# A change to a kernel

A Trainium2 kernel in raw Bass. Each change is traced through the code before it is run; then its result is given, and at the end why.

## The inputs

From the reference program:

~~~python
kernel_name = 'mk_prb_d1_jaxref_r8_6d0ed6'
~~~

The reference program's inputs, by name, type and shape:

~~~text
L0_attn_data: float32 [2, 1024, 512]
L0_attn_weight: float32 [512, 512]
L0_attn_mask: int32 [512, 512]
L0_ffn_w_gate: float32 [1376, 512]
L0_ffn_w_up: float32 [1376, 512]
L0_ffn_w_down: float32 [512, 1376]
L0_ffn_mlp_output_scale: float32 [512]
L0_ffn_lr_A: float32 [512, 64]
L0_ffn_lr_B: float32 [64, 512]
L0_ffn_up_reorder_index: int32 [512]
L0_ffn_down_reorder_index: int32 [1376]
~~~

## The kernel

This version passes the check below. Parts that the changes do not touch are left out, as marked.

~~~python
from contextlib import ExitStack
import concourse.bass as bass
from concourse import mybir
F32 = mybir.dt.float32
F16 = mybir.dt.float16
I32 = mybir.dt.int32
U32 = mybir.dt.uint32
ALU = mybir.AluOpType
ACT = mybir.ActivationFunctionType
AX = mybir.AxisListType
RMAX = bass.bass_isa.ReduceOp.max
P = 128
BLOCK = 16
SELECT = 128
MASK_BLOCK = 32
EPS = 1e-5
TOP = 448.0
LEVEL = 6.0
TINY = 1e-12
XS = 256.0
EXPONENT = 0x7F800000
HALF_BIT = 0x00400000
STEP = 2.0 ** 22
FLOOR = 1.5 * STEP
W1_TOP = 1024.0
LOW_CLIP = TINY * LEVEL
HIGH_CLIP = TOP * LEVEL
def blocks(ap):
    return ap.rearrange("p (b j) -> p b j", j=BLOCK)
def positive(n):
    return not isinstance(n, int) or n > 0
def spread(ap, nb):
    return ap.unsqueeze(2).broadcast_to([P, nb, BLOCK])
def ffn_kernel(nc, x, w_attn, mask, w_gate, w_up, w_down, out_scale, lr_a, lr_b, up_index, down_index, out,
               wdt_dram, acc_dram):
    bsz, q_len, D = x.shape
    T = bsz * q_len
    F = w_gate.shape[0]
    R = lr_a.shape[1]
    NT = T // P
    KT = D // P
    FT = -(-F // P)
    FL = F - (FT - 1) * P
    FP = FT * P
    NW = 2 * FT
    QX = D - SELECT
    QH = F - SELECT
    NBX = QX // BLOCK
    NBH = QH // BLOCK
    NBF = F // BLOCK
    CH = [(c, min(512, F - c)) for c in range(0, F, 512)]
    CT = [-(-n // P) for _, n in CH]
    CJ = [2 * sum(CT[:c]) for c in range(3)]
    TILES = [(m, sum(CT[:c]) + f) for c in range(3) for m in range(2) for f in range(CT[c])]
    GROUPS = [(g, min(4, FT - g)) for g in range(0, FT, 4)]
    NA = NT // 2
    assert NT == 16 and D == 512 and CT == [4, 4, 3] and len(GROUPS) == 3
    x_rows = x.rearrange("a s d -> (a s) d")
    out_rows = out.rearrange("a s d -> (a s) d").rearrange("(t p) d -> t p d", p=P)
    with ExitStack() as ctx:
        def sb(name, shape, dt):
            return ctx.enter_context(nc.sbuf_tensor(name, shape, dt))
        def sem(name):
            return ctx.enter_context(nc.semaphore(name))
        RH = sb("RH", [P, NT * F], F32)
        RW = sb("RW", [P, KT * NW * P], F32)
        RX = sb("RX", [P, NT * D], F32)
        RD = sb("RD", [P, FT * D], F32)
        hc = [RH[:, NT * at:NT * (at + n)].rearrange("p (t f) -> p t f", t=NT) for at, n in CH]
        x_raw = RH[:, 0:NT * D].rearrange("p (t d) -> p t d", t=NT)
        w_raw = RH[:, NT * D:(NT + NW) * D].rearrange("p (j d) -> p j d", j=NW)
        spare = [RH[:, (NT + NW + n) * D:(NT + NW + n + 1) * D] for n in range(4)]
        ws = spare[0:2]
        wth = [a.bitcast(F16).rearrange("p (s d) -> p s d", s=2) for a in spare[2:4]]
        assert (NT + NW + 4) * D <= NT * F
        side = RH[:, NT * D:NT * D + 3 * D]
        wq = [RW[:, D * CJ[c]:D * (CJ[c] + 2 * CT[c])].bitcast(F16).rearrange("p (s k n) -> p s k n", s=2, k=KT)
              for c in range(3)]
        at = 0
        def scratch(n):
            nonlocal at
            at += n
            return RW[:, at - n:at]
# ... lines 84 to 92 left out
        msum = scratch(2 * KT * D // MASK_BLOCK).rearrange("p (s b) -> p s b", s=2)
        assert at <= D * CJ[2]
        at = D * CJ[2]
        w1 = scratch(KT * D).bitcast(F16).rearrange("p (s k n) -> p s k n", s=2, k=KT)
        xs = [scratch(D) for _ in range(2)]
        assert at <= KT * NW * P
        at = 0
        ba, bz, bq = [None] * 2, [None] * 2, [None] * 2
        for p in range(2):
            ba[p], bz[p] = scratch(FP), scratch(FP)
            if p == 0:
                bq[p] = scratch(FP)
        assert at <= D * CJ[2]
        at = D * CJ[2]
        bq[1] = scratch(FP)
        xt = RX[:, :].bitcast(F16).rearrange("p (t s d) -> p t s d", t=NT, s=2)
# ... lines 109 to 119 left out
        qz = [sb(f"qz{p}", [P, QX], F32) for p in range(2)] + [side[:, D:D + QX]]
        qd = [sb(f"qd{p}", [P, D], F32) for p in range(2)] + [side[:, 2 * D:3 * D]]
        small = [sb(f"small{p}", [P, 3, NBH if p < 2 else NBX], F32) for p in range(3)]
        hb = sb("hb", [P, NT, NBF], F32)
        ones32 = hb[:, :, :].rearrange("p t b -> p (t b)")[:, 0:P]
        mv = sb("mv", [P, NT, 2], F32)
        rs = sb("rs", [P, 4, NT], F32)
        amx = sb("amx", [P, NT], F32)
        wmx = sb("wmx", [P, NW], F32)
        winv = sb("winv", [P, NW], F32)
        osc = sb("osc", [P, KT], F32)
        osn = sb("osn", [P, KT], F32)
        kd = sb("kd", [P, 2, KT], F32)
        sc = sb("sc", [P, 56], F32)
        ps = ctx.enter_context(nc.psum_tensor("ps", [P, 8, 512], F32))
        flat = ps[:, :, :].rearrange("p b n -> p (b n)")
        names = iter(range(56))
        def scalar():
            n = next(names)
            return sc[:, n:n + 1]
# ... lines 140 to 161 left out
        s_wdg = sem("w_down_gathered")
        s_xsc, s_wsc, s_dsc, s_hsc = (sem(f"{n}_scale_ready") for n in ("x", "gate_up", "down", "h"))
        w_rows, w_T1, w_h1, w_l1 = sem("w_rows"), sem("w_turned"), sem("w_split_high"), sem("w_split_low")
        a_mm, a_acc, a_st = sem("attn_product"), sem("attn_added"), sem("attn_stored")
# ... lines 166 to 170 left out
        class Quant:
            def __init__(self, n):
                self.P = sem(f"{n}_source_ready")
                self.bmax, self.t, self.iq = (sem(f"{n}_{s}") for s in ("bmax", "clipped", "inverse"))
                self.a, self.z, self.r = (sem(f"{n}_{s}") for s in ("scaled", "exponent", "magic"))
                self.w, self.q, self.dq = (sem(f"{n}_{s}") for s in ("shifted", "level", "dequantised"))
                self.kept, self.T = sem(f"{n}_kept"), sem(f"{n}_turned_back")
                self.hi, self.lo = sem(f"{n}_high"), sem(f"{n}_low")
        QW, QT, QD, QB = Quant("w"), Quant("x"), Quant("d"), Quant("h")
# ... lines 180 to 185 left out
        def tile_of(ap, t):
            return ap[:, bass.ds(t, 1), :].rearrange("p a d -> p (a d)")
        def xhalf(t, s):
            return xt[:, bass.ds(t, 1), s, :].rearrange("p a d -> p (a d)")
        def wqtile(c, j, s):
            return wq[c][:, s, :, bass.ds((j - CJ[c]) * P, P)]
        def four(ap):
            return ap.rearrange("p (k n) -> p k n", n=P)
        @block.sync
        def _(sp):
# ... lines 196 to 214 left out
            for f in range(FT):
                n = P if f < FT - 1 else FL
                sp.wait_ge(s_wdc, f + 1)
                sp.dma_start(wdt_dram[f * P:f * P + n, :], qd[f % 2][0:n, :]).then_inc(s_wds[f % 2], 16)
            with sp.Fori(0, NT) as t:
                sp.wait_ge(a_acc, t + 1)
# ... lines 221 to 223 left out
            def load(t, p):
                sp.dma_start(accb[p], acc_dram[bass.ds(t, 1)].rearrange("a p d -> p (a d)")).then_inc(b_ld[p], 16)
            def store(t, p):
                sp.wait_ge(b_out, t + 1)
                sp.dma_start(out_rows[bass.ds(t, 1)].rearrange("a p d -> p (a d)"), outb[p]).then_inc(b_st[p], 16)
# ... lines 229 to 271 left out
        def turn(dst, src):
            return nc.tensor.transpose(dst, src, ident[:, :])
        def turn4(dst, src):
            for k in range(KT):
                m = turn(dst[:, k * P:(k + 1) * P], src[:, k * P:(k + 1) * P])
            return m
        def three(dst, lh, ll, rh, rl, first, last):
            nc.tensor.matmul(dst, lh, rh, start=first, stop=False)
            nc.tensor.matmul(dst, lh, rl, start=False, stop=False)
            return nc.tensor.matmul(dst, ll, rh, start=False, stop=last)
        def xcol(t, s, k):
            return xt[:, bass.ds(t, 1), s, k * P:(k + 1) * P].rearrange("p a d -> p (a d)")
        @block.tensor
        def _(pe):
            pe.wait_ge(s_pool, 8)
            def norm_T(t, p):
                pe.wait_ge(n_xs, t + 1)
                if positive(t - 1):
                    pe.wait_ge(n_lo, t - 1)
                turn4(ps[:, 5 + p, :], xs[p]).then_inc(n_xT, 1)
# ... lines 292 to 315 left out
            for f in range(FT):
                n = P if f < FT - 1 else FL
                if f < 2:
                    pe.wait_ge(s_abc, 3 + f)
                else:
                    pe.wait_ge(s_wdc, f - 1)
                for c in range(KT):
                    m = turn(ps[0:n, 5 + f % 2, c * P:(c + 1) * P], wd_raw[:, c, f * P:f * P + n])
                m.then_inc(s_wdT, 1)
            def attn(t, p):
                if positive(t - 1):
                    pe.wait_ge(a_acc, t - 1)
                for k in range(KT):
                    m = three(ps[:, 3 + p, :], xcol(t, 0, k), xcol(t, 1, k), w1[:, 0, k, :], w1[:, 1, k, :],
                              k == 0, k == KT - 1)
                m.then_inc(a_mm, 1)
            def w_turn(j, p, bank):
                pe.wait_ge(w_rows, j + 1)
                if positive(j):
                    pe.wait_ge(w_l1, j)
                turn4(ps[:, bank, :], ws[p]).then_inc(w_T1, 1)
            def w_permute(j, p, bank):
                pe.wait_ge(w_l1, j + 1)
                for s in range(2):
                    for k in range(KT):
                        m = nc.tensor.matmul(ps[:, bank, :], wth[p][:, s, k * P:(k + 1) * P], onehot[:, k, :],
                                             start=(s + k == 0), stop=(s == 1 and k == KT - 1))
                m.then_inc(QW.P, 1)
            def turn_back(Z, j, src, bank):
                pe.wait_ge(Z.dq, j + 1)
                pe.wait_ge(Z.kept, j + 1)
                if positive(j):
                    pe.wait_ge(Z.lo, j)
                turn4(ps[:, bank, :], src).then_inc(Z.T, 1)
            def x_permute(t):
                if positive(t):
                    pe.wait_ge(QT.a, t)
                    pe.wait_ge(QT.kept, t)
                for s in range(2):
                    for k in range(KT):
                        m = nc.tensor.matmul(ps[:, 0, :], xcol(t, s, k), onehot[:, k, :],
                                             start=(s + k == 0), stop=(s == 1 and k == KT - 1))
                m.then_inc(QT.P, 1)
            def gate_up(c, t, p):
                n = CH[c][1]
                u = NT * c + t
                bank = (2, 2, 0)[c] + 2 * p
                if positive(u - 1):
                    pe.wait_ge(h_mul, u - 1)
                if c == 0:
                    pe.wait_ge(QT.lo, t + 1)
                for m in range(2):
                    cols = slice(m * CT[c] * P, m * CT[c] * P + n)
                    for k in range(KT):
                        last = three(ps[:, bank + m, 0:n], xcol(t, 0, k), xcol(t, 1, k),
                                     wq[c][:, 0, k, cols], wq[c][:, 1, k, cols], k == 0, k == KT - 1)
                last.then_inc(h_mm, 1)
            pe.wait_ge(s_w1f, KT)
            pe.wait_ge(s_w1l, 1)
            attn(0, 0)
            attn(1, 1)
            with pe.Fori(0, NA // 2 - 1) as i:
                attn(2 * i + 2, 0)
                attn(2 * i + 3, 1)
            J0 = CJ[1]
            w_turn(0, 0, 2)
            pe.wait_ge(s_onehot, KT)
            w_permute(0, 0, 0)
            w_turn(1, 1, 2)
            pe.wait_ge(s_abc, KT)
            w_permute(1, 1, 7)
            w_turn(2, 0, 2)
            for j in range(J0):
                if j + 2 < J0:
                    pe.wait_ge(QW.kept, j + 1)
                    pe.wait_ge(QW.a, j + 1)
                    w_permute(j + 2, j % 2, (0, 7)[j % 2])
                turn_back(QW, j, qd[j % 2], 1)
                if j + 3 < J0:
                    w_turn(j + 3, (j + 3) % 2, 2)
                attn(NA + j, j % 2)
            pe.wait_ge(QW.a, J0)
            pe.wait_ge(QW.kept, J0)
            w_turn(J0, 0, 7)
            x_permute(0)
            pe.wait_ge(QW.lo, J0)
            turn_back(QT, 0, qd[0], 1)
            x_permute(1)
            pe.wait_ge(a_acc, NT)
            pe.wait_ge(w_l1, J0)
            pe.wait_ge(s_wdc, FT)
            def pair0(i, last=False, more=True):
                t = 2 * i
                j = i + J0
                turn_back(QT, t + 1, qd[1], 1)
                if not last:
                    x_permute(t + 2)
                w_permute(j, 0, 7)
                gate_up(0, t, 0)
                if not last:
                    turn_back(QT, t + 2, qd[0], 1)
                    x_permute(t + 3)
                turn_back(QW, j, qd[2], 6)
                pe.wait_ge(QW.a, j + 1)
                w_turn(j + 1, 0, 7)
                gate_up(0, t + 1, 1)
            pair0(0)
            with pe.Fori(1, NT // 2 - 1) as i:
                pair0(i)
            pair0(NT // 2 - 1, last=True)
            J1 = CJ[2]
            def pair1(i, w=True, more=True):
                t = 2 * i
                j = i + J1
                if w:
                    w_permute(j, 0, 7)
                gate_up(1, t, 0)
                if w:
                    turn_back(QW, j, qd[0], 6)
                    if more:
                        w_turn(j + 1, 0, 7)
                gate_up(1, t + 1, 1)
            pe.wait_ge(QW.lo, J1)
            with pe.Fori(0, NW - J1 - 1) as i:
                pair1(i)
            pair1(NW - J1 - 1, more=False)
            with pe.Fori(NW - J1, NT // 2) as i:
                pair1(i, w=False)
            pe.wait_ge(s_wdg, 16 * FT)
            pe.wait_ge(QW.lo, NW)
            pe.wait_ge(QT.lo, NT)
            def turn_groups(Z, src, t, bank):
                for g, (f0, nf) in enumerate(GROUPS):
                    for f in range(f0, f0 + nf):
                        m = turn(ps[:, bank + g, (f - f0) * P:(f - f0 + 1) * P], src[:, f * P:(f + 1) * P])
                    m.then_inc(Z.T, 1)
            for c in range(KT):
                if c:
                    pe.wait_ge(QD.lo, 3 * c)
                if c == 0:
                    pe.wait_ge(h_mul, 2 * NT)
                for f in range(FT):
                    m = turn(flat[:, 5 * 512 + f * P:5 * 512 + (f + 1) * P], wd_rows[:, f, c, :])
                m.then_inc(QD.P, 1)
                for q in range(3):
                    gate_up(2, 4 * c + q, q % 2)
                pe.wait_ge(QD.dq, c + 1)
                pe.wait_ge(QD.kept, c + 1)
                turn_groups(QD, bq[0], c, 5)
                gate_up(2, 4 * c + 3, 1)
            def down(t, p):
                pe.wait_ge(QB.lo, 3 * t + 3)
                if positive(t - 1):
                    pe.wait_ge(b_out, t - 1)
                for f in range(FT):
                    cols = slice(f * P, (f + 1) * P)
                    m = three(ps[:, p, :].rearrange("p (c d) -> p c d", c=KT), ht[:, p, 0, cols], ht[:, p, 1, cols],
                              wd[:, f, :, 0, :], wd[:, f, :, 1, :], f == 0, f == FT - 1)
                m.then_inc(b_mm, 1)
            def b_turn(t, p):
                pe.wait_ge(QB.dq, t + 1)
                pe.wait_ge(QB.kept, t + 1)
                turn_groups(QB, bq[p], t, 2 + 3 * p)
            pe.wait_ge(h_mul, 3 * NT)
            pe.wait_ge(QD.lo, 3 * KT)
            b_turn(0, 0)
            b_turn(1, 1)
            down(0, 0)
            with pe.Fori(1, NT // 2) as i:
                b_turn(2 * i, 0)
                down(2 * i - 1, 1)
                b_turn(2 * i + 1, 1)
                down(2 * i, 0)
            down(NT - 1, 1)
        class Tile:
            def __init__(self, v, Z, t, src, nb, lo, hi, k, a, z, dq, sm, bmax=None):
                self.v, self.Z, self.t, self.src, self.nb = v, Z, t, src, nb
                self.lo, self.hi, self.k, self.a, self.z, self.dq, self.sm = lo, hi, k, a, z, dq, sm
                self.n = nb * BLOCK
                self.bmax = sm[:, 0, 0:nb] if bmax is None else bmax
            def maxima(self):
                self.v.wait_ge(self.Z.P, self.t + 1)
                nc.vector.tensor_reduce(self.bmax, blocks(self.src), AX.X, ALU.max,
                                        apply_absolute_value=True).then_inc(self.Z.bmax, 1)
            def clip(self, wait=True):
                if wait:
                    self.v.wait_ge(self.Z.bmax, self.t + 1)
                nc.vector.tensor_scalar(self.sm[:, 1, 0:self.nb], self.bmax, self.lo, self.hi,
                                        ALU.max, ALU.min).then_inc(self.Z.t, 1)
            def inverse(self):
                self.v.wait_ge(self.Z.t, self.t + 1)
                nc.vector.reciprocal(self.sm[:, 2, 0:self.nb], self.sm[:, 1, 0:self.nb]).then_inc(self.Z.iq, 1)
            def scaled(self):
                self.v.wait_ge(self.Z.iq, self.t + 1)
                parts = self.src if isinstance(self.src, list) else [self.src]
                at = 0
                for s in parts:
                    n = s.shape[-1]
                    b = at // BLOCK
                    m = nc.vector.scalar_tensor_tensor(
                        out=blocks(self.a[:, at:at + n]), in0=blocks(s), scalar=LEVEL,
                        in1=spread(self.sm[:, 2, b:b + n // BLOCK], n // BLOCK), op0=ALU.mult, op1=ALU.mult)
                    at += n
                m.then_inc(self.Z.a, 1)
            def exponent(self):
                self.v.wait_ge(self.Z.a, self.t + 1)
                nc.vector.tensor_scalar(self.z[:, 0:self.n].bitcast(I32), self.a[:, 0:self.n].bitcast(I32),
                                        EXPONENT, HALF_BIT, ALU.bitwise_and, ALU.bitwise_or).then_inc(self.Z.z, 1)
            def shifted(self):
                self.v.wait_ge(self.Z.r, self.t + 1)
                n = self.n
                nc.vector.scalar_tensor_tensor(out=self.a[:, 0:n], in0=self.z[:, 0:n], scalar=FLOOR,
                                               in1=self.a[:, 0:n], op0=ALU.add, op1=ALU.add).then_inc(self.Z.w, 1)
            def level(self):
                self.v.wait_ge(self.Z.w, self.t + 1)
                n = self.n
                nc.vector.scalar_tensor_tensor(out=self.a[:, 0:n], in0=self.z[:, 0:n], scalar=FLOOR,
                                               in1=self.a[:, 0:n], op0=ALU.add, op1=ALU.subtract,
                                               reverse1=True).then_inc(self.Z.q, 1)
            def dequantised(self):
                self.v.wait_ge(self.Z.q, self.t + 1)
                n = self.n
                nc.vector.scalar_tensor_tensor(out=blocks(self.dq[:, 0:n]), in0=blocks(self.a[:, 0:n]), scalar=self.k,
                                               in1=spread(self.sm[:, 1, 0:self.nb], self.nb), op0=ALU.mult,
                                               op1=ALU.mult).then_inc(self.Z.dq, 1)
            def head(self):
                self.maxima()
                self.clip()
                self.inverse()
                self.scaled()
                self.exponent()
            def tail(self):
                self.shifted()
                self.level()
                self.dequantised()
        def magic(act, Z, t, n, z):
            act.wait_ge(Z.z, t + 1)
            nc.scalar.activation(z[:, 0:n], z[:, 0:n], ACT.Relu, bias=nfloor, scale=STEP).then_inc(Z.r, 1)
        @block.vector
        def _(v):
            V = nc.vector
            steps = [0]
            def link(ins):
                steps[0] += 1
                ins.then_inc(s_dc, 1)
                v.wait_ge(s_dc, steps[0])
            V.memset(nfloor, -FLOOR).then_inc(s_norm, 1)
            for t in range(NT):
                if t % (NT // 4) == 0:
                    v.wait_ge(s_xl[t // (NT // 4)], 16)
                last = V.bn_stats(bst[:, t, :], x_raw[:, t, :])
            link(last)
            for t in range(NT):
                last = V.bn_aggr(mv[:, t, :], bst[:, t, :])
            link(last)
            link(V.tensor_scalar(rs[:, 0, :], mv[:, :, 1], EPS, None, ALU.add))
            V.tensor_copy(rs[:, 1, :], rs[:, 0, :]).then_inc(s_var, 1)
# ... lines 573 to 580 left out
            def norm_max(t, p):
                v.wait_ge(n_xs, t + 1)
                V.tensor_reduce(amx[:, bass.ds(t, 1)], xs[p], AX.X, ALU.max, apply_absolute_value=True).then_inc(n_mx, 1)
            def norm_low(t, p):
                v.wait_ge(n_hi, t + 1)
                V.scalar_tensor_tensor(out=xhalf(t, 1), in0=ps[:, 5 + p, :], scalar=XS, in1=xhalf(t, 0),
                                       op0=ALU.mult, op1=ALU.subtract).then_inc(n_lo, 1)
# ... lines 588 to 638 left out
            def acc(t, p):
                v.wait_ge(a_mm, t + 1)
                V.scalar_tensor_tensor(out=tile_of(x_raw, t), in0=ps[:, 3 + p, :], scalar=w1s, in1=tile_of(x_raw, t),
                                       op0=ALU.mult, op1=ALU.add).then_inc(a_acc, 1)
            v.wait_ge(s_wl, 16 * NW)
            v.wait_ge(s_w1s, 1)
            def w_max(j):
                return V.tensor_reduce(wmx[:, bass.ds(j, 1)], tile_of(w_raw, j), AX.X, ALU.max, apply_absolute_value=True)
            per = NW // (NA - 1)
            for j in range(NW - per * (NA - 1)):
                w_max(per * (NA - 1) + j)
            with v.Fori(0, (NA - 2) // 2) as i:
# ... lines 651 to 654 left out
            for q in range(per):
                last = w_max(per * (NA - 2) + q)
            link(last)
            for n, m, dst in ((3, 0, awg), (4, 1, awu)):
                cols = [(CJ[c] + m * CT[c], CT[c]) for c in range(3)]
                for c, (j0, w) in enumerate(cols):
                    last = V.tensor_reduce(rs[:, m, c:c + 1], wmx[:, j0:j0 + w], AX.X, ALU.max)
                link(last)
                V.tensor_reduce(dst, rs[:, m, 0:3], AX.X, ALU.max).then_inc(s_amax[n], 1)
            acc(NA - 2, 0)
# ... lines 665 to 672 left out
            for c in range(3):
                for m, s in enumerate((tmp, tmp2)):
                    j0 = CJ[c] + m * CT[c]
                    V.tensor_copy(winv[:, j0:j0 + CT[c]], s.broadcast_to([P, CT[c]])).then_inc(s_wsc, 1)
            V.tensor_tensor(xg, sx, swg, ALU.mult).then_inc(s_xsc, 1)
# ... lines 678 to 690 left out
            def low1(j, p, bank):
                v.wait_ge(w_h1, j + 1)
                V.tensor_tensor(wth[p][:, 1, :], ps[:, bank, :], wth[p][:, 0, :], ALU.subtract).then_inc(w_l1, 1)
            def low2(c, j, bank):
                v.wait_ge(QW.hi, j + 1)
                V.tensor_tensor(wqtile(c, j, 1), four(ps[:, bank, :]), wqtile(c, j, 0), ALU.subtract).then_inc(QW.lo, 1)
            def w_tile(j, b, bank):
                return Tile(v, QW, j, ps[:, bank, 0:QX], NBX, LOW_CLIP, HIGH_CLIP, 1.0 / LEVEL, qa[b], qz[b], qd[b],
                            small[b])
            for p in range(2):
                v.wait_ge(s_wds[p], 16 * ((FT + 1 - p) // 2))
            J0 = CJ[1]
            low1(0, 0, 2)
            low1(1, 1, 2)
            w_tile(0, 0, 0).head()
            for j in range(J0):
                now = w_tile(j, j % 2, (0, 7)[j % 2])
                new = w_tile(j + 1, 1 - j % 2, (7, 0)[j % 2]) if j + 1 < J0 else None
                if new:
                    new.maxima()
                now.shifted()
                if new:
                    new.clip()
                now.level()
                if new:
                    new.inverse()
                if j >= 2:
                    v.wait_ge(QW.T, j - 1)
                now.dequantised()
                if j >= 1:
                    low2(0, j - 1, 1)
                if new:
                    new.scaled()
                if j + 2 < J0:
                    low1(j + 2, j % 2, 2)
                if new:
                    new.exponent()
                if j >= 1:
                    acc(NA + j - 1, (j - 1) % 2)
            low1(J0, 0, 7)
            low2(0, J0 - 1, 1)
            acc(NT - 1, 1)
            v.wait_ge(s_xsc, 6)
            v.wait_ge(a_st, 16 * NT)
            def x_tile(t, p):
                return Tile(v, QT, t, ps[:, 0, 0:QX], NBX, lox, hix, k6x, qa[p], qz[p], qd[p], small[p])
            def x_tail(t, p):
                if isinstance(t, int) and t < 2:
                    v.wait_ge(QW.T, J0)
                else:
                    v.wait_ge(QT.T, t - 1)
                x_tile(t, p).tail()
            def x_low(t):
                v.wait_ge(QT.hi, t + 1)
                V.tensor_tensor(xhalf(t, 1), ps[:, 1, :], xhalf(t, 0), ALU.subtract).then_inc(QT.lo, 1)
            def h_mult(c, t, p):
                n = CH[c][1]
                u = NT * c + t
                v.wait_ge(h_silu, u + 1)
                V.scalar_tensor_tensor(out=tile_of(hc[c], t), in0=ps[:, (3, 3, 1)[c] + 2 * p, 0:n], scalar=xu,
                                       in1=tile_of(hc[c], t), op0=ALU.mult, op1=ALU.mult).then_inc(h_mul, 1)
            def h_max(c, t):
                at, n = CH[c]
                v.wait_ge(h_mul, NT * c + t + 1)
                V.tensor_reduce(hb[:, bass.ds(t, 1), at // BLOCK:(at + n) // BLOCK].rearrange("p a b -> p (a b)"),
                                blocks(tile_of(hc[c], t)), AX.X, ALU.max, apply_absolute_value=True).then_inc(h_red, 1)
            def x_half(t, p, done, ahead):
                if ahead > 0:
                    x_low(t + 1)
                if ahead > 1:
                    x_tile(t + 2, p).head()
                if done:
                    h_mult(0, t - 1, 1 - p)
                if ahead > 1:
                    x_tail(t + 2, p)
                if done:
                    h_max(0, t - 1)
            def pair0(i, first=False, last=False):
                t = 2 * i
                j = i + J0
                x_half(t, 0, not first, 1 if last else 2)
                w_tile(j, 2, 7).head()
                x_half(t + 1, 1, True, 0 if last else 2)
                if positive(j - J0):
                    v.wait_ge(QW.T, j)
                w_tile(j, 2, 7).tail()
                low1(j + 1, 0, 7)
                low2(1, j, 6)
            x_tile(0, 0).head()
            x_tail(0, 0)
            x_low(0)
            x_tile(1, 1).head()
            x_tail(1, 1)
            pair0(0, first=True)
            with v.Fori(1, NT // 2 - 1) as i:
                pair0(i)
            pair0(NT // 2 - 1, last=True)
            h_mult(0, NT - 1, 1)
            h_max(0, NT - 1)
            J1 = CJ[2]
            def pair1(i, first=False, w=True, more=True):
                t = 2 * i
                j = i + J1
                if not first:
                    h_mult(1, t - 1, 1)
                if w:
                    w_tile(j, 0, 7).head()
                if not first:
                    h_max(1, t - 1)
                if w:
                    if not first:
                        v.wait_ge(QW.T, j)
                    w_tile(j, 0, 7).tail()
                h_mult(1, t, 0)
                if w and more:
                    low1(j + 1, 0, 7)
                h_max(1, t)
                if w:
                    low2(2, j, 6)
            v.wait_ge(QT.T, NT)
            pair1(0, first=True)
            with v.Fori(1, NW - J1 - 1) as i:
                pair1(i)
            pair1(NW - J1 - 1, more=False)
            with v.Fori(NW - J1, NT // 2) as i:
                pair1(i, w=False)
            h_mult(1, NT - 1, 1)
            for b in bq[0:1]:
                V.memset(b[:, F:FP], 0.0).then_inc(s_zero, 1)
            h_max(1, NT - 1)
            v.wait_ge(s_dsc, 5)
            def lows(Z, t, bank, dst):
                for g, (f0, nf) in enumerate(GROUPS):
                    v.wait_ge(Z.hi, 3 * t + g + 1)
                    hi, lo = dst(f0, nf)
                    V.tensor_tensor(lo, four(ps[:, bank + g, 0:nf * P]), hi, ALU.subtract).then_inc(Z.lo, 1)
            def h_done(t, p):
                h_mult(2, t, p)
                h_max(2, t)
            for c in range(KT):
                d = Tile(v, QD, c, flat[:, 5 * 512:5 * 512 + QH], NBH, lod, hid, kd[:, 1, c:c + 1], ba[0], bz[0], bq[0],
                         small[0])
                d.head()
                h_done(4 * c, 0)
                if c:
                    v.wait_ge(QD.T, 3 * c)
                d.tail()
                h_done(4 * c + 1, 1)
                h_done(4 * c + 2, 0)
                lows(QD, c, 5, lambda f0, nf: (wd[:, f0:f0 + nf, c, 0, :], wd[:, f0:f0 + nf, c, 1, :]))
                h_done(4 * c + 3, 1)
            v.wait_ge(h_red, 3 * NT)
            V.tensor_reduce(ah, hb[:, :, :].rearrange("p t b -> p (t b)"), AX.X, ALU.max).then_inc(s_amax[6], 1)
            V.memset(bq[1][:, F:FP], 0.0).then_inc(s_zero, 1)
            v.wait_ge(s_gmax[6], 1)
            link(V.tensor_scalar(sh, gh, 1.0 / top, TINY, ALU.mult, ALU.max))
            link(V.reciprocal(k1h, sh))
            V.tensor_scalar(loh, sh, LOW_CLIP, None, ALU.mult).then_inc(s_hsc, 1)
            V.tensor_scalar(hih, sh, HIGH_CLIP, None, ALU.mult).then_inc(s_hsc, 1)
            V.tensor_scalar(k6h, k1h, 1.0 / LEVEL, None, ALU.mult).then_inc(s_hsc, 1)
            V.tensor_tensor(sdh, sh, sdo, ALU.mult).then_inc(s_hsc, 1)
            v.wait_ge(s_hsc, 4)
            def b_tile(t, p):
                parts = [tile_of(hc[c], t)[:, 0:min(n, QH - at)] for c, (at, n) in enumerate(CH)]
                return Tile(v, QB, t, parts, NBH, loh, hih, k6h, ba[p], bz[p], bq[p], small[p],
                            bmax=hb[:, bass.ds(t, 1), 0:NBH].rearrange("p a b -> p (a b)"))
            def b_low(t, p, g):
                f0, nf = GROUPS[g]
                v.wait_ge(QB.hi, 3 * t + g + 1)
                hi, lo = (four(ht[:, p, s, f0 * P:(f0 + nf) * P]) for s in range(2))
                V.tensor_tensor(lo, four(ps[:, 2 + 3 * p + g, 0:nf * P]), hi, ALU.subtract).then_inc(QB.lo, 1)
            def result(p, i):
                v.wait_ge(b_mm, 2 * i + p + 1)
                v.wait_ge(b_ld[p], 16 * (i + 1))
                if positive(i):
                    v.wait_ge(b_st[p], 16 * i)
                V.scalar_tensor_tensor(out=outb[p], in0=ps[:, p, :], scalar=sdh, in1=accb[p],
                                       op0=ALU.mult, op1=ALU.add).then_inc(b_out, 1)
            def b_step(t, p, lows=True, res=None, last=False):
                now, new = b_tile(t, p), None if last else b_tile(t + 1, 1 - p)
                now.shifted()
                if new:
                    new.clip(wait=False)
                now.level()
                if new:
                    new.inverse()
                if positive(t - 1):
                    v.wait_ge(QB.T, 3 * (t - 1))
                now.dequantised()
# ... lines 880 to 885 left out
                if lows:
                    b_low(t - 1, 1 - p, 1)
                    b_low(t - 1, 1 - p, 2)
                if res is not None:
                    result(p, res)
            first = b_tile(0, 0)
            first.clip(wait=False)
            first.inverse()
            first.scaled()
            first.exponent()
            b_step(0, 0, lows=False)
            b_step(1, 1)
            with v.Fori(1, NT // 2 - 1) as i:
                b_step(2 * i, 0, res=i - 1)
                b_step(2 * i + 1, 1, res=i - 1)
            b_step(NT - 2, 0, res=NT // 2 - 2)
            b_step(NT - 1, 1, res=NT // 2 - 2, last=True)
            for g in range(3):
                b_low(NT - 1, 1, g)
# ... lines 905 to 907 left out
        def _(act):
            A = nc.scalar
            act.wait_ge(s_var, 1)
            A.activation(rs[:, 1, :], rs[:, 1, :], ACT.Sqrt).then_inc(s_sqrt, 1)
            def norm(t, p):
                if positive(t - 1):
                    act.wait_ge(n_xT, t - 1)
                    act.wait_ge(n_mx, t - 1)
                A.activation(xs[p], tile_of(x_raw, t), ACT.Identity, scale=rs[:, 2, bass.ds(t, 1)],
                             bias=rs[:, 3, bass.ds(t, 1)]).then_inc(n_xs, 1)
            def norm_high(t, p):
                act.wait_ge(n_xT, t + 1)
                A.activation(xhalf(t, 0), ps[:, 5 + p, :], ACT.Copy, scale=XS).then_inc(n_hi, 1)
# ... lines 921 to 937 left out
            def wd_copy(f):
                n = P if f < FT - 1 else FL
                act.wait_ge(s_wdT, f + 1)
                if f >= 2:
                    act.wait_ge(s_wds[f % 2], 16 * (f // 2))
                A.activation(qd[f % 2][0:n, :], ps[0:n, 5 + f % 2, :], ACT.Copy).then_inc(s_wdc, 1)
            wd_copy(0)
            wd_copy(1)
# ... lines 946 to 948 left out
            for f in range(2, FT):
                wd_copy(f)
            act.wait_ge(s_wsc, 6)
            for p in range(2):
                act.wait_ge(s_wds[p], 16 * ((FT + 1 - p) // 2))
            def rows(j, p, single=False):
                if positive(j - 1):
                    act.wait_ge(w_T1, j if single else j - 1)
                A.activation(ws[p], tile_of(w_raw, j), ACT.Copy, scale=winv[:, bass.ds(j, 1)]).then_inc(w_rows, 1)
            def high1(j, p, bank, single=False):
                act.wait_ge(w_T1, j + 1)
                if positive(j - 1):
                    act.wait_ge(QW.P, j if single else j - 1)
                A.activation(wth[p][:, 0, :], ps[:, bank, :], ACT.Copy).then_inc(w_h1, 1)
            def high2(c, j, bank):
                act.wait_ge(QW.T, j + 1)
                A.activation(wqtile(c, j, 0), four(ps[:, bank, :]), ACT.Copy).then_inc(QW.hi, 1)
            def kept(Z, t, dst, bank, scale, free, n):
                act.wait_ge(Z.a, t + 1)
                if positive(n):
                    act.wait_ge(free, n)
                A.activation(dst[:, QX:D], ps[:, bank, QX:D], ACT.Copy, scale=scale).then_inc(Z.kept, 1)
            J0 = CJ[1]
            rows(0, 0)
            rows(1, 1)
            high1(0, 0, 2)
            rows(2, 0)
            high1(1, 1, 2)
            kept(QW, 0, qd[0], 0, 1.0, None, 0)
            magic(act, QW, 0, QX, qz[0])
            for j in range(J0):
                if j + 3 < J0:
                    rows(j + 3, (j + 3) % 2)
                if j + 2 < J0:
                    if j == 0:
                        act.wait_ge(s_w1l, 1)
                    high1(j + 2, j % 2, 2)
                if j >= 1:
                    high2(0, j - 1, 1)
                if j + 1 < J0:
                    p = 1 - j % 2
                    kept(QW, j + 1, qd[p], (0, 7)[p], 1.0, QW.T, j)
                    magic(act, QW, j + 1, QX, qz[p])
            rows(J0, 0, single=True)
            high1(J0, 0, 7, single=True)
            high2(0, J0 - 1, 1)
            act.wait_ge(s_xsc, 6)
            act.wait_ge(a_st, 16 * NT)
            def x_kept(t, p):
                first = isinstance(t, int) and t < 2
                kept(QT, t, qd[p], 0, k1x, QW.T if first else QT.T, J0 if first else t - 1)
            def x_high(t):
                act.wait_ge(QT.T, t + 1)
                A.activation(xhalf(t, 0), ps[:, 1, :], ACT.Copy).then_inc(QT.hi, 1)
            def silu(c, t, p):
                n = CH[c][1]
                act.wait_ge(h_mm, NT * c + t + 1)
                A.activation(tile_of(hc[c], t), ps[:, (2, 2, 0)[c] + 2 * p, 0:n], ACT.Silu, scale=xg).then_inc(h_silu, 1)
            x_kept(0, 0)
            magic(act, QT, 0, QX, qz[0])
            x_high(0)
            x_kept(1, 1)
            magic(act, QT, 1, QX, qz[1])
            def x_half(t, p, done, ahead):
                if ahead > 0:
                    x_high(t + 1)
                if ahead > 1:
                    x_kept(t + 2, p)
                    magic(act, QT, t + 2, QX, qz[p])
                if done:
                    silu(0, t - 1, 1 - p)
            def w_kept(j, dst):
                kept(QW, j, dst, 7, 1.0, QW.T, j)
            def pair0(i, first=False, last=False):
                t = 2 * i
                j = i + J0
                x_half(t, 0, not first, 1 if last else 2)
                rows(j + 1, 0, single=True)
                w_kept(j, qd[2])
                magic(act, QW, j, QX, qz[2])
                x_half(t + 1, 1, True, 0 if last else 2)
                high1(j + 1, 0, 7, single=True)
                high2(1, j, 6)
            pair0(0, first=True)
            with act.Fori(1, NT // 2 - 1) as i:
                pair0(i)
            pair0(NT // 2 - 1, last=True)
            silu(0, NT - 1, 1)
            J1 = CJ[2]
            def pair1(i, first=False, w=True, more=True):
                t = 2 * i
                j = i + J1
                if not first:
                    silu(1, t - 1, 1)
                if w:
                    w_kept(j, qd[0])
                    magic(act, QW, j, QX, qz[0])
                    if more:
                        rows(j + 1, 0, single=True)
                silu(1, t, 0)
                if w:
                    if more:
                        high1(j + 1, 0, 7, single=True)
                    high2(2, j, 6)
            act.wait_ge(QT.T, NT)
            pair1(0, first=True)
            with act.Fori(1, NW - J1 - 1) as i:
                pair1(i)
            pair1(NW - J1 - 1, more=False)
            with act.Fori(NW - J1, NT // 2) as i:
                pair1(i, w=False)
            silu(1, NT - 1, 1)
            act.wait_ge(s_dsc, 5)
            for c in range(KT):
                act.wait_ge(QD.a, c + 1)
                if c:
                    act.wait_ge(QD.T, 3 * c)
                A.activation(bq[0][:, QH:F], flat[:, 5 * 512 + QH:5 * 512 + F], ACT.Copy,
                             scale=kd[:, 0, c:c + 1]).then_inc(QD.kept, 1)
                magic(act, QD, c, QH, bz[0])
                for q in range(3):
                    silu(2, 4 * c + q, q % 2)
                for g, (f0, nf) in enumerate(GROUPS):
                    act.wait_ge(QD.T, 3 * c + g + 1)
                    A.activation(wd[:, f0:f0 + nf, c, 0, :], four(ps[:, 5 + g, 0:nf * P]), ACT.Copy).then_inc(QD.hi, 1)
                silu(2, 4 * c + 3, 1)
            act.wait_ge(s_hsc, 4)
            act.wait_ge(s_zero, 2)
            def b_kept(t, p):
                if positive(t - 1):
                    act.wait_ge(QB.T, 3 * (t - 1))
                at, n = CH[2]
                A.activation(bq[p][:, QH:F], tile_of(hc[2], t)[:, QH - at:n], ACT.Copy, scale=k1h).then_inc(QB.kept, 1)
            def b_highs(t, p):
                if positive(t - 1):
                    act.wait_ge(b_mm, t - 1)
                for g, (f0, nf) in enumerate(GROUPS):
                    act.wait_ge(QB.T, 3 * t + g + 1)
                    A.activation(four(ht[:, p, 0, f0 * P:(f0 + nf) * P]), four(ps[:, 2 + 3 * p + g, 0:nf * P]),
                                 ACT.Copy).then_inc(QB.hi, 1)
            b_kept(0, 0)
            magic(act, QB, 0, QH, bz[0])
            def b_step(t, p, last=False):
                if not last:
                    b_kept(t + 1, 1 - p)
                    magic(act, QB, t + 1, QH, bz[1 - p])
                b_highs(t, p)
            b_step(0, 0)
            b_step(1, 1)
            with act.Fori(1, NT // 2 - 1) as i:
                b_step(2 * i, 0)
                b_step(2 * i + 1, 1)
            b_step(NT - 2, 0)
            b_step(NT - 1, 1, last=True)
_INS = ['L0_attn_data', 'L0_attn_weight', 'L0_attn_mask', 'L0_ffn_w_gate', 'L0_ffn_w_up', 'L0_ffn_w_down',
        'L0_ffn_mlp_output_scale', 'L0_ffn_lr_A', 'L0_ffn_lr_B', 'L0_ffn_up_reorder_index',
        'L0_ffn_down_reorder_index']
def kernel(**inputs):
    import numpy as _np
    import concourse.bacc as _bacc
    from concourse import mybir as _mybir
    from concourse.bass_utils import run_bass_kernel_spmd as _run
    nc = _bacc.Bacc("TRN2", target_bir_lowering=False, num_devices=1)
    arrays, args = {}, []
    for name in _INS:
        a = _np.ascontiguousarray(inputs[name])
        arrays[f"in_{name}_dram"] = a
        args.append(nc.dram_tensor(f"in_{name}_dram", a.shape, _mybir.dt.from_np(a.dtype), kind="ExternalInput").ap())
    shape = inputs['L0_attn_data'].shape
    width, hidden = inputs['L0_ffn_w_down'].shape
    tiles = shape[0] * shape[1] // 128
    args.append(nc.dram_tensor("out_0_dram", shape, _mybir.dt.float32, kind="ExternalOutput").ap())
    args.append(nc.dram_tensor("w_down_turned_dram", (hidden, width), _mybir.dt.float32, kind="Internal").ap())
    args.append(nc.dram_tensor("acc_dram", (tiles, 128, width), _mybir.dt.float32, kind="Internal").ap())
# ... lines 1123 to 1126 left out
~~~

## The check

Each version is built for the chip and then run in the instruction-level simulator with its race detector on. The run must end, and the outputs must be finite and agree with the reference within bounds. A version can fail by a data race, a semaphore race, a deadlock, NaN or inf, wrong values, a read of memory that it has not written, or a refusal by the build. The simulator fills memory that was never written with NaN and refuses most reads of bytes that still belong to an earlier tile.

## Change 1, to the kernel above

~~~diff
--- before.py
+++ after.py
@@ -404,7 +404,7 @@
             pe.wait_ge(a_acc, NT)
             pe.wait_ge(w_l1, J0)
             pe.wait_ge(s_wdc, FT)
-            def pair0(i, last=False, more=True):
+            def pair0(i, last=False):
                 t = 2 * i
                 j = i + J0
                 turn_back(QT, t + 1, qd[1], 1)
@@ -415,10 +415,10 @@
                 if not last:
                     turn_back(QT, t + 2, qd[0], 1)
                     x_permute(t + 3)
-                turn_back(QW, j, qd[2], 6)
                 pe.wait_ge(QW.a, j + 1)
                 w_turn(j + 1, 0, 7)
                 gate_up(0, t + 1, 1)
+                turn_back(QW, j, qd[2], 6)
             pair0(0)
             with pe.Fori(1, NT // 2 - 1) as i:
                 pair0(i)
@@ -430,11 +430,12 @@
                 if w:
                     w_permute(j, 0, 7)
                 gate_up(1, t, 0)
+                if w and more:
+                    pe.wait_ge(QW.a, j + 1)
+                    w_turn(j + 1, 0, 7)
+                gate_up(1, t + 1, 1)
                 if w:
                     turn_back(QW, j, qd[0], 6)
-                    if more:
-                        w_turn(j + 1, 0, 7)
-                gate_up(1, t + 1, 1)
             pe.wait_ge(QW.lo, J1)
             with pe.Fori(0, NW - J1 - 1) as i:
                 pair1(i)
@@ -755,27 +756,29 @@
                 V.tensor_reduce(hb[:, bass.ds(t, 1), at // BLOCK:(at + n) // BLOCK].rearrange("p a b -> p (a b)"),
                                 blocks(tile_of(hc[c], t)), AX.X, ALU.max, apply_absolute_value=True).then_inc(h_red, 1)
             def x_half(t, p, done, ahead):
-                if ahead > 0:
-                    x_low(t + 1)
-                if ahead > 1:
+                if ahead:
                     x_tile(t + 2, p).head()
                 if done:
                     h_mult(0, t - 1, 1 - p)
-                if ahead > 1:
+                if ahead:
                     x_tail(t + 2, p)
                 if done:
                     h_max(0, t - 1)
             def pair0(i, first=False, last=False):
                 t = 2 * i
                 j = i + J0
-                x_half(t, 0, not first, 1 if last else 2)
+                x_low(t + 1)
+                if not first:
+                    low2(1, j - 1, 6)
+                x_half(t, 0, not first, not last)
                 w_tile(j, 2, 7).head()
-                x_half(t + 1, 1, True, 0 if last else 2)
-                if positive(j - J0):
+                if not last:
+                    x_low(t + 2)
+                if not first:
                     v.wait_ge(QW.T, j)
                 w_tile(j, 2, 7).tail()
+                x_half(t + 1, 1, True, not last)
                 low1(j + 1, 0, 7)
-                low2(1, j, 6)
             x_tile(0, 0).head()
             x_tail(0, 0)
             x_low(0)
@@ -787,6 +790,7 @@
             pair0(NT // 2 - 1, last=True)
             h_mult(0, NT - 1, 1)
             h_max(0, NT - 1)
+            low2(1, CJ[2] - 1, 6)
             J1 = CJ[2]
             def pair1(i, first=False, w=True, more=True):
                 t = 2 * i
@@ -800,18 +804,18 @@
                 if w:
                     if not first:
                         v.wait_ge(QW.T, j)
+                        low2(2, j - 1, 6)
                     w_tile(j, 0, 7).tail()
                 h_mult(1, t, 0)
                 if w and more:
                     low1(j + 1, 0, 7)
                 h_max(1, t)
-                if w:
-                    low2(2, j, 6)
             v.wait_ge(QT.T, NT)
             pair1(0, first=True)
             with v.Fori(1, NW - J1 - 1) as i:
                 pair1(i)
             pair1(NW - J1 - 1, more=False)
+            low2(2, NW - 1, 6)
             with v.Fori(NW - J1, NT // 2) as i:
                 pair1(i, w=False)
             h_mult(1, NT - 1, 1)
@@ -1010,30 +1014,33 @@
             x_kept(1, 1)
             magic(act, QT, 1, QX, qz[1])
             def x_half(t, p, done, ahead):
-                if ahead > 0:
-                    x_high(t + 1)
-                if ahead > 1:
+                if done:
+                    silu(0, t - 1, 1 - p)
+                if ahead:
                     x_kept(t + 2, p)
                     magic(act, QT, t + 2, QX, qz[p])
-                if done:
-                    silu(0, t - 1, 1 - p)
             def w_kept(j, dst):
                 kept(QW, j, dst, 7, 1.0, QW.T, j)
             def pair0(i, first=False, last=False):
                 t = 2 * i
                 j = i + J0
-                x_half(t, 0, not first, 1 if last else 2)
+                x_high(t + 1)
+                if not first:
+                    high2(1, j - 1, 6)
+                x_half(t, 0, not first, not last)
                 rows(j + 1, 0, single=True)
                 w_kept(j, qd[2])
                 magic(act, QW, j, QX, qz[2])
-                x_half(t + 1, 1, True, 0 if last else 2)
+                if not last:
+                    x_high(t + 2)
+                x_half(t + 1, 1, True, not last)
                 high1(j + 1, 0, 7, single=True)
-                high2(1, j, 6)
             pair0(0, first=True)
             with act.Fori(1, NT // 2 - 1) as i:
                 pair0(i)
             pair0(NT // 2 - 1, last=True)
             silu(0, NT - 1, 1)
+            high2(1, CJ[2] - 1, 6)
             J1 = CJ[2]
             def pair1(i, first=False, w=True, more=True):
                 t = 2 * i
@@ -1041,20 +1048,21 @@
                 if not first:
                     silu(1, t - 1, 1)
                 if w:
+                    if not first:
+                        high2(2, j - 1, 6)
                     w_kept(j, qd[0])
                     magic(act, QW, j, QX, qz[0])
                     if more:
                         rows(j + 1, 0, single=True)
                 silu(1, t, 0)
-                if w:
-                    if more:
-                        high1(j + 1, 0, 7, single=True)
-                    high2(2, j, 6)
+                if w and more:
+                    high1(j + 1, 0, 7, single=True)
             act.wait_ge(QT.T, NT)
             pair1(0, first=True)
             with act.Fori(1, NW - J1 - 1) as i:
                 pair1(i)
             pair1(NW - J1 - 1, more=False)
+            high2(2, NW - 1, 6)
             with act.Fori(NW - J1, NT // 2) as i:
                 pair1(i, w=False)
             silu(1, NT - 1, 1)
~~~

### Trace

1. The diff, hunk by hunk.
 - PE `pair0`: signature loses `more`; `turn_back(QW, j, qd[2], 6)` moves from before `w_turn(j + 1, 0, 7)` to after `gate_up(0, t + 1, 1)`. Banks 6, 7, 4, 5; `QW.dq`, `QW.kept`, `QW.lo`, `QW.T`.
 - PE `pair1`: `w_turn` gains `QW.a >= j + 1` and precedes `gate_up(1, t + 1, 1)`; `turn_back(QW, j, qd[0], 6)` is last.
 - DVE `x_half`: `x_low` leaves; `ahead` becomes a flag. DVE `pair0`: `x_low` calls placed directly; `low2(1, j - 1, 6)` one trip late; w tail before `x_half(t + 1, ...)`.
 - DVE after `pair0`: `low2(1, CJ[2] - 1, 6)`. DVE `pair1`: `low2(2, j - 1, 6)` late, and `low2(2, NW - 1, 6)` after the last w trip.
 - ACT `x_half`: silu first, `x_high` leaves. ACT `pair0`: `x_high` direct, `high2(1, j - 1, 6)` late. ACT `pair1` and the two tail calls mirror DVE.

2. Constants: CT = [4, 4, 3], so CJ = [0, 8, 16], J0 = 8, J1 = 16, FT = 11, NW = 22. `pair0` runs i = 0..7 with j = 8..15; w trips of `pair1` run i = 0..5 with j = 16..21.

3. Do the late `low2`/`high2` cover every index once? In `pair0`, i = 1..7 handles j - 1 = 8..14, and the call with CJ[2] - 1 handles 15. In `pair1`, i = 1..5 handles 16..20, and NW - 1 handles 21. `QW.hi` and `QW.lo` therefore keep their counts, and the chunk passed (1 or 2) matches each index. Complete.

4. Can bank 6 be overwritten early? PE `turn_back(Z, j, ...)` waits `Z.lo >= j`. For j = 9 at the end of trip i = 1 it needs `QW.lo >= 9`, raised by `low2(1, 8, 6)` early in DVE trip 1. That one waits `QW.hi >= 9`, whose ACT `high2(1, 8, 6)` waits `QW.T >= 9`, from PE trip 0. The chain is ordered and has no cycle.

5. Deadlock, first trip (t = 0, j = 8).
 - PE: `turn_back(QT, 1)` has its dq and kept from the prologue; `x_permute(2)`, `w_permute(8, 0, 7)` with `w_l1 >= 9`, and `gate_up(0, 0, 0)` with `QT.lo >= 1` follow.
 - `turn_back(QT, 2)` needs `QT.dq >= 3` and `QT.kept >= 3`: DVE does `x_low(1)`, head 2 and tail 2; ACT does `x_high(1)`, `x_kept(2)` and magic. None waits for later PE work.
 - PE then waits `QW.a >= 9`, from the w head, and `w_rows >= 10`; ACT `rows(9)` waits `w_T1 >= 9`, already there. `gate_up(0, 1, 1)` needs `QT.lo >= 2`, from `x_low(1)`.
 - The final `turn_back(QW, 8)` needs `QW.dq >= 9`. DVE first does `x_low(2)`, which needs `x_high(2)` and `QT.T >= 3`; both come before that PE point. It proceeds.
 - DVE `x_half(1, ...)` uses `QT.P >= 4` and `h_silu >= 1`, both reachable; `low1(9)` uses `w_h1 >= 10` after `w_T1 >= 10`.

6. Deadlock, middle and last. For i = 4 (t = 8, j = 12), `gate_up(0, 9, 1)` needs `h_mul >= 8`, from `h_mult(0, 7)` in the first half of DVE trip 4; its silu waits `h_mm >= 8` from PE trip 3. Satisfied. For i = 7 (t = 14, j = 15), `x_low(15)` is placed directly and nothing ahead is requested. After it, `high2(1, 15, 6)` waits `QW.T >= 16`, which PE issues before `pair1`'s `QW.lo >= 16`. No cycle.

7. The moved `turn_back` carried waits with it: `pe.wait_ge(Z.dq, j + 1)`, `pe.wait_ge(Z.kept, j + 1)`, and `Z.lo >= j`. In the old order these stood before `w_turn(j + 1, 0, 7)`. Which readers of bank 7 must finish before that `w_turn` overwrites it? DVE reads `ps[:, 7, 0:QX]` in maxima and scaled; ACT reads `ps[:, 7, QX:D]` in `w_kept(j, qd[2])`, through `kept(QW, j, dst, 7, ...)`.

8. The DVE readers: `pe.wait_ge(QW.a, j + 1)` is still there, and `scaled` raises `QW.a` after the last read of the bank. Closed for columns 0 to 383.

9. The ACT reader: is `kept` ordered before `w_turn(j + 1)` in `pair0`? Waits left before it, trip 0: `QW.a >= 9`, `w_rows >= 10`, `w_l1 >= 9`.
 - `w_rows = 10` comes from `rows(j + 1, 0, single=True)`, which ACT issues before `w_kept(j, qd[2])`. It proves nothing about kept.
 - `w_l1 >= 9` is `low1(8)`, before the permute.
 - Could `turn_back(QT, t + 2)` help? Its `QT.kept >= 3` is `x_kept(2)`, also ahead of `w_kept(8)`; its `QT.lo >= 2` is `x_low(1)`, which depends only on `x_high(1)`. `x_permute(3)` waits `QT.a >= 3` and `QT.kept >= 3`, from the DVE `scaled` of x tile 2 and `x_kept(2)`.
 - `kept` itself starts with `act.wait_ge(Z.a, t + 1)`, i.e. `QW.a >= 9`. So the same increment releases the ACT read and the PE write.
 No wait separates them.

10. Overlap: `turn4` with k = 3 writes columns 384:512 of bank 7, exactly `QX:D` (512 - 128 = 384), on all 128 partitions. The earlier transposes already write the same bank while ACT reads it. The Trainium skill on PSUM says that a TensorE write and a ScalarE read of one bank and quadrant together raise a collision, disjoint columns included. The same gap recurs for j = 9..15; a middle trip, j = 12, has `w_rows >= 14` from `rows(13)`, again ahead of `w_kept(12)`.

11. `pair1`: does its moved `w_turn` have the same gap? ACT there issues `w_kept(j, qd[0])` before `rows(j + 1, ...)`, and PE waits `w_rows >= j + 2`. The Trainium skill gives ScalarE a strict FIFO queue, so the later rows' completion follows the earlier kept there. The new `QW.a` wait covers DVE. The hole is in `pair0` alone.

12. Remaining places. DVE `v.wait_ge(QW.T, j)` still guards `qd[2]` before the w tail, and ACT `kept` has `QW.T >= j`. `x_low(t + 2)` reads bank 1 after `QT.hi`, and the next `turn_back(QT, t + 3)` waits `QT.lo >= t + 3`, so bank 1 is protected. Gate banks 2 to 5 keep their `h_mul` guard.

13. Weighing: progress, counts and late halves hold. What fails is the lost `QW.kept >= j + 1` ahead of `w_turn(j + 1, 0, 7)` in `pair0`, unordered on every trip from the first. Wrong values could follow only from the same clash, so the race detector should meet it first: a data race on PSUM bank 7 between the ACT kept read and the PE transpose is forecast.

Verdict before the run: it fails with a data race (chance of passing: 4 in 100).

### Result

The version failed with a data race.

~~~text
PsumBankConflict: PSUM bank conflict (core 0): Activation READ(ps) and the earlier PE WRITE(ps) both use PSUM bank 7, partitions 0-31, and nothing orders them: the earlier instruction is PE instruction #536 and engine Activation is only synchronized with PE instructions through #497.
Prior Instruction I-985 :  PE Matmult out=[dt.float32@ps_set+3840:[[4096, 128], [1, 128]]] in=[dt.float32@ident_set:[[128, 128], [1, 128]], dt.float32@RH_set+19712:[[22016, 128], [1, 128]]] start_tensor_calc=True stop_tensor_calc=True is_transpose=True tile_size=(128, 128) tile_position=(0, 0) 
Current Instruction I-4268 : ACT Activation wait:S[w_turned_back]>=8 out=[dt.float32@RH_set+9600:[[22016, 128], [1, 128]]] in=[dt.float32@ps_set+3968:[[4096, 128], [1, 128]], 0, 1, 0] func=ActivationFunctionType.Copy  update:S[w_kept]++1
~~~

## Trying a fix

Step 9 found it: PE #536 writes bank 7 at `ps_set+3840` (`w_turn(9, 0, 7)`), while ACT I-4268, `w_kept(8, qd[2])`, reads `ps_set+3968`. PE needs `QW.kept >= j + 1` before that turn in `pair0`. Step 11 clears `pair1`.

~~~diff
--- before.py
+++ after.py
@@ -416,4 +416,5 @@
                     turn_back(QT, t + 2, qd[0], 1)
                     x_permute(t + 3)
+                pe.wait_ge(QW.kept, j + 1)
                 pe.wait_ge(QW.a, j + 1)
                 w_turn(j + 1, 0, 7)
~~~

With the wait, PE overwrites bank 7 only after ACT has read columns 384 to 511 on every `pair0` trip; `QW.a` still covers the DVE readers. ACT's `kept` needs `QW.a >= j + 1` and `QW.T >= j`, both raised without the later turn, so no cycle forms. The main remaining risk is `pair1`, where the later `w_rows` increment alone must prove the earlier ACT read finished; ACT issue order makes that likely to hold. Chance of passing: 90 in 100.

The patched version passed the check.

The pass confirms that the one `QW.kept` wait in `pair0` clears the reported conflict, and that no deadlock or wrong value hid behind it, in the simulator; the patched version was not run on a chip. The patch cures the fault. It gives up only the unsafe overlap of that read with the transpose and keeps the late `turn_back`. `pair1` does not need the wait: there `rows(j + 1, 0, single=True)` follows `w_kept(j, qd[0])` on ACT, and PE waits for those rows.

## Why change 1 failed

One increment, `QW.a >= j + 1`, releases both the ACT read and the PE write, so it cannot order them. Before the change `pe.wait_ge(Z.kept, j + 1)` inside `turn_back` stood ahead of the transpose. The failing kernel can also go wrong on a chip: by the Trainium skill on PSUM, such a clash raises a collision even on disjoint columns, and k = 3 could also overwrite the data being read.

The trace in hindsight. The forecast was right, and steps 9 and 10 decided it. The result confirms the bank, the engines and the first trip. The pass of the patched version supports steps 4 to 6 on progress and step 3 on the late halves, in the simulator. It also bears out step 11: `pair1` got no wait on `QW.kept` before its `w_turn`, and the check accepted the order through `rows` following `w_kept`. The trace named no second fault, and none showed.

To carry over. When a helper that contains waits is moved past a write to shared memory, such as a transpose into a PSUM bank, list its waits and check that each earlier reader of that memory on another engine is still covered. A wait on one engine's reads does not cover another engine's read released by the same increment.
